# A change to a kernel

A Trainium2 kernel in raw Bass. Each change is traced through the code before it is run; then its result is given, and at the end why.

## The inputs

The reference program's inputs, by name, type and shape:

~~~text
x: float32 [16, 128, 128]
ctx_1024: float32 [16, 128, 128]
L0_attn_ln_gamma: float32 [128]
L0_attn_ln_beta: float32 [128]
L0_attn_w_qkv: float32 [3072, 128]
L0_attn_w_out: float32 [128, 1024]
L0_attn_b_out: float32 [128]
L0_ffn_w_gate: float32 [128, 8]
L0_ffn_c_fc: float32 [8, 128, 384]
L0_ffn_c_proj: float32 [8, 192, 128]
L1_attn_w_qkv: float32 [128, 3072]
L1_attn_w_out: float32 [1024, 128]
L1_attn_b_out: float32 [128]
L1_attn_ln_gamma: float32 [128]
L1_attn_ln_beta: float32 [128]
L1_xattn_Wq: float32 [128, 128]
L1_xattn_bq: float32 [128]
L1_xattn_Wk: float32 [128, 128]
L1_xattn_bk: float32 [128]
L1_xattn_Wv: float32 [128, 128]
L1_xattn_bv: float32 [128]
L1_xattn_Wo: float32 [128, 128]
L1_xattn_bo: float32 [128]
L1_ffn_wf: float32 [128, 128]
L1_ffn_uf: float32 [128, 128]
L1_ffn_bf: float32 [128]
L1_ffn_wi: float32 [128, 128]
L1_ffn_ui: float32 [128, 128]
L1_ffn_bi: float32 [128]
L1_ffn_wc: float32 [128, 128]
L1_ffn_uc: float32 [128, 128]
L1_ffn_bc: float32 [128]
L1_ffn_wo: float32 [128, 128]
L1_ffn_uo: float32 [128, 128]
L1_ffn_bo: float32 [128]
L1_ffn_in_c: float32 [128]
~~~

## The kernel

This version passes the check below. Parts that the changes do not touch are left out, as marked.

~~~python
import math
from contextlib import ExitStack, contextmanager
import numpy as np
import concourse.bass as bass
from concourse import mybir
FP32 = mybir.dt.float32
BF16 = mybir.dt.bfloat16
ALU = mybir.AluOpType
ACT = mybir.ActivationFunctionType
AX = mybir.AxisListType
P = 128
NB = 16
D = 128
SPAN = 512
BIG = 1e30
N_EXP = 8
CAPACITY = 512
D_FF = 384
HALF = D_FF // 2
@contextmanager
def stage_semaphores(nc, stage):
    taken = []
    def sem(name):
        taken.append(nc.alloc_semaphore(name=f"{stage}_{name}"))
        return taken[-1]
# ... lines 26 to 28 left out
def wait(eng, sem, value):
    if isinstance(value, int) and value <= 0:
        return
    eng.wait_ge(sem, value)
def exists(b):
    return not isinstance(b, int) or 0 <= b < NB
def spread(ap, shape):
    return ap.rearrange("p (n o) -> p n o", o=1).broadcast_to(shape)
# ... lines 37 to 50 left out
def linker(eng, sem, base=0, spare=None):
    count = [0]
    def link(ins):
        count[0] += 1
        ins.then_inc(sem, 1)
        wait_alone(eng, sem, base + count[0], spare)
    return link
def attention_stage(nc, kind, x_all, xin_all, consts, weights):
    rope = kind == "rope"
    heads = {"causal": 16, "plain": 32, "rope": 16}[kind]
# ... lines 61 to 78 stand in the diff
    def heads_of(g):
        if rope:
            return [(32 * g, 0, 4 * g + n) for n in range(4)]
        per = 128 // dh
        return [(dh * (g % per), 4 * (g // per) + n, (4 * (g // per) + n) * per + g % per)
                for n in range(4)]
    with ExitStack() as ctx:
        def sb(name, shape, dt=FP32):
            return ctx.enter_context(nc.sbuf_tensor(f"{kind}_{name}", shape, dt))
        def pb(name):
            return ctx.enter_context(nc.psum_tensor(f"{kind}_{name}", [P, SPAN], FP32))
        sem = ctx.enter_context(stage_semaphores(nc, kind))
        def pair(name, shape):
            return [sb(f"{name}{i}", shape) for i in range(2)]
        xin = pair("xin", [P, D])
        xT = pair("xT", [P, P])
        if rope:
            qT = pair("qT", [P, P])
            qr = pair("qr", [P, 2, P])
            kT = pair("kT", [P, 4, P])
# ... lines 99 to 110 stand in the diff
        z2 = pair("z2", [P, D])
        zt = sb("zt", [P, D])
# ... lines 113 to 120 left out
        ppt = [pb("ppt0"), pb("ppt1")]
        po = [pb("po0"), pb("po1")]
        made = {k: sem(f"made_{k}") for k in names}
# ... lines 124 to 138 stand in the diff
        stats_ready = sem("stats_ready")
        z2_ready = sem("z2_ready")
# ... lines 141 to 147 left out
        pool_started = sem("pool_started")
        def bank_free(eng, b, n):
# ... lines 150 to 161 stand in the diff
            for b in range(-2, 2):
                body(b, b % 2)
# ... lines 164 to 168 left out
        with nc.Block() as block:
            @block.tensor
            def _(pe):
                def scores(b, g, p, t):
                    if g == 0:
                        wait(pe, moved["q0"], b + 1)
# ... lines 175 to 189 left out
                    for n, (r, c, h) in enumerate(heads_of(g)):
                        mm = pe.matmul(s[:, n * P:(n + 1) * P], qT[p][r:r + dh, c * P:(c + 1) * P],
# ... lines 192 to 194 left out
                def item(k, b, p, bank):
                    m = pmm[bank]
                    if k == "xt":
                        wait(pe, xin_ready, b + 1)
                        mm = pe.transpose(m[:, 0:P], xin[p][:, :], consts["ident"])
                    elif k == "q0" and rope:
                        wait(pe, moved["xt"], b + 1)
                        pe.matmul(m[:, 0:P], weights["wq"], xT[p][:, :], start=True, stop=True)
                        mm = pe.matmul(m[:, P:2 * P], weights["wq_turned"], xT[p][:, :],
                                       start=True, stop=True)
                    elif k[0] in "qk":
                        wait(pe, moved["xt"], b + 1)
                        first = (0 if k[0] == "q" else inner) + int(k[1]) * SPAN
                        for n in range(4):
                            mm = pe.matmul(m[:, n * P:(n + 1) * P],
                                           weights["wqkv"][:, first + n * P:first + (n + 1) * P],
                                           xT[p][:, :], start=True, stop=True)
                    elif k[0] == "v":
# ... lines 213 to 228 stand in the diff
                                           start=c == 0, stop=c == inner // P - 1)
                    mm.then_inc(made[k], 1)
                def body(b, p):
                    for g in range(G):
                        t = b * G + g
                        bs = b + (g + 2) // G
                        if exists(bs):
                            scores(bs, (g + 2) % G, (p + (g + 2) // G) % 2, t + 2)
                        for n, (k, slot, off) in enumerate(ITEMS):
                            if slot == g and exists(b + off):
# ... lines 239 to 245 stand in the diff
                                                  prob[g % 2][:, n * P:(n + 1) * P],
                                                  consts["ident"])
                            mm.then_inc(prob_turned, 1)
# ... lines 249 to 268 stand in the diff
                m = pmm[bank]
                on_act = k not in ON_VECTOR
                wait(eng, made[k], b + 1)
                def copy(out, in_, scale=1.0):
                    if on_act:
                        return eng.activation(out, in_, ACT.Copy, scale=scale)
                    if scale == 1.0:
                        return eng.tensor_copy(out, in_)
                    return eng.tensor_scalar(out, in_, scale, None, ALU.mult)
                if k == "xt":
                    if kind == "causal":
                        ins = eng.tensor_scalar(xT[p][:, :], m[:, 0:P], weights["gamma_col"],
                                                weights["beta_col"], ALU.mult, ALU.add)
                    else:
                        ins = copy(xT[p][:, :], m[:, 0:P])
                elif k[0] == "q":
                    ins = copy(qT[p][:, int(k[1]) * SPAN:(int(k[1]) + 1) * SPAN], m[:, :], dh ** -0.5)
                elif k[0] == "k":
                    ins = copy(kT[p][:, int(k[1]) * SPAN:(int(k[1]) + 1) * SPAN], m[:, :])
                elif k[0] == "v":
# ... lines 289 to 297 stand in the diff
                act.preload_act_table(ACT.Exp)
                def body(b, p):
                    for g in range(G):
                        t = b * G + g
                        be, ge = b + (g + 1) // G, (g + 1) % G
                        if exists(be):
                            wait(act, max_ready, t + 2)
                            wait(act, prob_turned, t)
# ... lines 306 to 329 stand in the diff
                            wait(dve, scores_made, t + 3)
                            wait(dve, prob_ready, t - 1)
                            dve.tensor_reduce(negmax[:, gm % 4, :],
                                              psc[gm % 2][:, :].rearrange("p (h k) -> p h k", h=4),
                                              AX.X, ALU.max, negate=True).then_inc(max_ready, 1)
                        for n, (k, slot, off) in enumerate(ITEMS):
                            if slot != g or not exists(b + off) or k not in ON_VECTOR:
                                continue
                            bi, pi, m = b + off, (p + off) % 2, pmm[n % 2]
                            if k == "y":
                                wait(dve, made[k], bi + 1)
                                wait(dve, xres_ready, bi + 1)
                                dve.tensor_tensor(z[pi][:, :], m[:, 0:P],
                                                  weights["bout"] if kind == "plain" else xres[pi][:, :],
                                                  op=ALU.add).then_inc(moved[k], 1)
                            elif k == "q0" and rope:
                                wait(dve, made[k], bi + 1)
                                dve.scalar_tensor_tensor(qr[pi][:, 0, :], m[:, 0:P], weights["bq"],
                                                         consts["cos_q"], ALU.add, ALU.mult)\
                                   .then_inc(qr_ready, 1)
                                dve.scalar_tensor_tensor(qr[pi][:, 1, :], m[:, P:2 * P],
                                                         weights["bq_turned"], consts["sin_q"],
                                                         ALU.add, ALU.mult).then_inc(qr_ready, 1)
                                wait(dve, qr_ready, 2 * bi + 2)
                                dve.tensor_tensor(qT[pi][:, :], qr[pi][:, 0, :], qr[pi][:, 1, :],
# ... lines 355 to 380 stand in the diff
                            wait_alone(dve, zst_ready, b, dve_spare)
                            dve.bn_aggr(mv[:, 1 - p, :], st[:, 0, :]).then_inc(stats_ready, 1)
                        if kind == "plain" and g == 1 and exists(b - 2):
# ... lines 384 to 388 left out
            @block.gpsimd
# ... lines 390 to 395 stand in the diff
                    link(pool.tensor_scalar(zt[:, :], zz[p][:, :], stats[:, p, 0:1], None, ALU.subtract))
                    ins = pool.tensor_tensor(out, zt[:, :], rs[:, 0:1].broadcast_to([P, D]), op=ALU.mult)
                    if last:
                        ins.then_inc(last, 1)
# ... lines 400 to 402 left out
                def body(b, p):
                    if exists(b + 2):
                        wait_alone(pool, made["xt"], b + 1, pool_spare)
                        pool.tensor_copy(xin[p][:, :], xin_all[:, bass.ds((b + 2) * D, D)])\
                            .then_inc(xin_ready, 1)
                    if rope and exists(b + 1):
                        q = (p + 1) % 2
                        wait_alone(pool, pv_made, b * G, pool_spare)
                        pool.tensor_tensor(kT[q][:, :, :],
# ... lines 412 to 420 stand in the diff
                                           op=ALU.add).then_inc(xres_ready, 1)
                    elif exists(b):
                        pool.tensor_copy(xres[p][:, :], x_all[:, bass.ds(b * D, D)])\
                            .then_inc(xres_ready, 1)
                    if kind == "plain" and exists(b - 2):
# ... lines 426 to 443 left out
def layer_norm_all(nc, name, consts, z, x_all):
    with ExitStack() as ctx:
        def sem(n):
            return ctx.enter_context(nc.semaphore(f"{name}_ln_{n}"))
        st = ctx.enter_context(nc.sbuf_tensor(f"{name}_st", [P, NB, 6], FP32))
        mv = ctx.enter_context(nc.sbuf_tensor(f"{name}_mv", [P, NB, 2], FP32))
        rs = ctx.enter_context(nc.sbuf_tensor(f"{name}_rs", [P, 3, NB], FP32))
# ... lines 451 to 466 left out
            def _(pool):
                pool.wait_ge(variances, NB)
                link = linker(pool, step)
                link(pool.tensor_scalar(rs[:, 0, :], mv[:, :, 1], 1e-5, None, ALU.add))
                newton_rsqrt(pool, link, rs[:, 1, :], rs[:, 0, :], rs[:, 2, :],
                             consts["neg_half"][:, 0:NB])
def alignment_stage(nc, consts, x_all, ctx_all, ctxT_all):
    R1 = P + 1
    ctx = ExitStack()
    with ctx:
        sem = ctx.enter_context(stage_semaphores(nc, "dtw"))
        def sb(name, shape, where=ctx):
            return where.enter_context(nc.sbuf_tensor(f"dtw_{name}", shape, FP32))
# ... lines 480 to 482 left out
        with ExitStack() as part:
# ... lines 484 to 491 left out
            turn = [part.enter_context(nc.psum_tensor(f"dtw_turn{i}", [P, SPAN], FP32)) for i in range(4)]
            dist = [part.enter_context(nc.psum_tensor(f"dtw_dist{i}", [P, SPAN], FP32)) for i in range(4)]
# ... lines 494 to 561 left out
                def _(pool):
                    for c in range(4):
                        pool.wait_ge(s_ready, c + 1)
                        pool.tensor_tensor(chunk(sq, c), chunk(s, c), chunk(s, c), op=ALU.mult)\
                            .then_inc(sq_ready, 1)
                        pool.wait_ge(sq_ready, c + 1)
                        pool.tensor_tensor(chunk(sq, c), chunk(a, c), chunk(sq, c), op=ALU.subtract)\
                            .then_inc(r_ready, 1)
                @block.sync
                def _(sp):
                    for c in range(4):
                        sp.wait_ge(d_ready, c + 1)
                        sp.dma_start(dist_dram[4 * c:4 * c + 4].rearrange("b i j -> i b j"),
                                     chunk(a, c).rearrange("i (b j) -> i b j", b=4)).then_inc(d_stored, 16)
                    sp.wait_ge(d_stored, 64)
# ... lines 577 to 584 left out
                def _(sp):
                    sp.dma_start(rows[:, 1:R1, 1:R1], dist_dram).then_inc(d_loaded, 16)
                    sp.wait_ge(row_ready, P)
                    sp.wait_ge(edges, 3)
                    sp.dma_start(cost_dram.rearrange("b i j -> b (i j)"), cost[:, :])\
                      .then_inc(cost_stored, 16)
                    sp.wait_ge(cost_stored, 16)
# ... lines 592 to 624 left out
                def _(sp):
                    sp.dma_start(here[:, :, :], cost_dram[:, 1:R1, :].rearrange("b i j -> i b j"))\
                      .then_inc(cost_loaded, 16)
                    sp.wait_ge(jump_ready, 1)
                    sp.dma_start(jump_dram.rearrange("b i j -> i b j"),
                                 jump[:, :].rearrange("i (b j) -> i b j", b=NB)).then_inc(jump_stored, 16)
                    sp.wait_ge(jump_stored, 16)
                @block.scalar
                def _(act):
                    act.dma_start(above[:, :, :], cost_dram[:, 0:P, :].rearrange("b i j -> i b j"))\
                       .then_inc(cost_loaded, 16)
                    act.wait_ge(cost_loaded, 32)
                @block.gpsimd
                def _(pool):
                    pool.iota(col[:, :].rearrange("p (b j) -> p b j", b=NB), pattern=[[256, NB], [1, P]],
                              base=1, channel_multiplier=0,
                              allow_small_or_imprecise_dtypes=True).then_inc(col_ready, 1)
# ... lines 642 to 670 left out
                def _(sp):
                    sp.dma_start(table[:, :], jump_dram.rearrange("b i j -> b (i j)"))\
                      .then_inc(table_loaded, 16)
                @block.gpsimd
                def _(pool):
                    pool.iota(col_b[:, :], pattern=[[1, P]], base=1, channel_multiplier=256,
                              allow_small_or_imprecise_dtypes=True).then_inc(col_ready, 1)
# ... lines 678 to 706 left out
                def _(pe):
                    pe.matmul(hi_bank[:, 0:NB], enter[:, :], consts["ident"][0:NB, 0:NB], start=True,
                              stop=True).then_inc(hi_made, 1)
                    for c in range(4):
                        pe.wait_ge(path_ready, c + 1)
                        for m in range(4):
                            b = 4 * c + m
                            mm = pe.matmul(add[c][:, m * D:(m + 1) * D], junk[:, b * P:(b + 1) * P],
                                           ctx_all[:, b * D:(b + 1) * D], start=True, stop=True)
                        mm.then_inc(added, 1)
# ... lines 717 to 749 left out
        moved = ctx.enter_context(nc.semaphore(f"{name}_moved"))
        with nc.Block() as block:
            @block.tensor
            def _(pe):
                for b in range(NB):
                    mm = pe.transpose(banks[b // 4][:, b % 4 * P:(b % 4 + 1) * P],
                                      x_all[:, b * D:(b + 1) * D], consts["ident"])
                    if b % 4 == 3:
                        mm.then_inc(turned, 1)
            @block.scalar
            def _(act):
                for c in (0, 2):
                    act.wait_ge(turned, c + 1)
                    act.activation(xT_all[:, c * SPAN:(c + 1) * SPAN], banks[c][:, :], ACT.Copy)\
                       .then_inc(moved, 1)
            @block.vector
            def _(dve):
                for c in (1, 3):
                    dve.wait_ge(turned, c + 1)
                    dve.tensor_copy(xT_all[:, c * SPAN:(c + 1) * SPAN], banks[c][:, :]).then_inc(moved, 1)
def experts_stage(nc, consts, weights, x_all):
    with ExitStack() as ctx:
        sem = ctx.enter_context(stage_semaphores(nc, "moe"))
        def sb(name, shape, dt=FP32):
            return ctx.enter_context(nc.sbuf_tensor(f"moe_{name}", shape, dt))
# ... lines 775 to 779 left out
        with ExitStack() as part:
            def pb(name, shape, dt=FP32):
                return part.enter_context(nc.sbuf_tensor(f"gate_{name}", shape, dt))
            logits = part.enter_context(nc.psum_tensor("gate_logits", [P, SPAN], FP32))
# ... lines 784 to 799 left out
                def _(pe):
                    for b in range(NB):
                        mm = pe.matmul(logits[:, b * N_EXP:(b + 1) * N_EXP], xT[:, b * P:(b + 1) * P],
                                       weights["L0_ffn_w_gate"][:, :], start=True, stop=True)
                    mm.then_inc(logits_made, 1)
                    pe.wait_ge(shifted, 2)
                    pe.matmul(place[:, 0:GE], consts["before"], picks[:, :, :], start=True, stop=False)
                    pe.matmul(place[:, 0:GE], consts["ones"], before[:, :, :], start=False, stop=True)\
                      .then_inc(placed, 1)
                @block.scalar
                def _(act):
                    act.preload_act_table(ACT.Exp)
                    act.wait_ge(shifted, 1)
                    act.activation(e[:, :, :], e[:, :, :], ACT.Exp).then_inc(exped, 1)
# ... lines 814 to 850 left out
        with ExitStack() as part:
            up = [[part.enter_context(nc.psum_tensor(f"moe_{n}{u}", [P, SPAN], FP32)) for n in "ag"]
                  for u in range(3)]
            down = [part.enter_context(nc.psum_tensor(f"moe_down{e}", [P, SPAN], FP32)) for e in range(2)]
# ... lines 855 to 869 left out
            with nc.Block() as block:
# ... lines 871 to 904 left out
                def _(act):
                    act.preload_act_table(ACT.Silu)
                    def turn(c, pair, earlier, present):
                        k = c * PAIRS + pair
                        if present:
                            for u in range(3):
                                wait(act, unit_made, 3 * k + u + 1)
                                act.activation(act_a[u][:, :], up[u][0][:, :], ACT.Silu)\
                                   .then_inc(silu_ready, 1)
                    turns(act, turn)
                @block.vector
                def _(dve):
                    def turn(c, pair, earlier, present):
# ... lines 918 to 924 left out
                        if earlier:
                            before = (pair - 1) % PAIRS
                            cb = c if pair else c - 1
                            for e in range(2):
                                wait(dve, down_made, 2 * k - 1 + e)
                                for m in range(4):
# ... lines 931 to 935 left out
                                    dve.scalar_tensor_tensor(
                                        zb, down[e][:, m * D:(m + 1) * D],
                                        gate2[:, bass.ds(b * N_EXP + 2 * before + e, 1)], base,
                                        ALU.mult, ALU.add).then_inc(summed, 1)
                    turns(dve, turn)
        layer_norm_all(nc, "moe", consts, z, x_all)
def context_keys(nc, consts, weights, ctxT_all, turned, kT_all, v_all):
    with ExitStack() as ctx:
        sem = ctx.enter_context(stage_semaphores(nc, "keys"))
        k_banks = [[ctx.enter_context(nc.psum_tensor(f"keys_k{i}{n}", [P, SPAN], FP32)) for n in range(2)]
                   for i in range(2)]
# ... lines 947 to 953 stand in the diff
            def _(act):
                for n, name in enumerate(("L1_xattn_Wk", "L1_xattn_Wq")):
                    src = weights[name][:, :].rearrange("p (h s d) -> p h s d", h=16, s=2)
                    dst = turned[n].rearrange("p (h s d) -> p h s d", h=16, s=2)
# ... lines 958 to 966 stand in the diff
                    cols = ctxT_all[:, c * SPAN:(c + 1) * SPAN]
                    wait(pe, k_ready, c - 1)
# ... lines 969 to 974 left out
                    for m in range(4):
                        b = 4 * c + m
                        mm = pe.matmul(v_banks[c][:, m * P:(m + 1) * P], ctxT_all[:, b * P:(b + 1) * P],
# ... lines 978 to 980 left out
            def _(dve):
                def by_batch(t):
                    return t.rearrange("p (o j) -> p o j", o=1).broadcast_to([P, 4, P])
                for c in range(4):
                    dve.wait_ge(k_made, c + 1)
                    for n, (bias, table) in enumerate((("L1_xattn_bk", "cos"), ("L1_xattn_bk_turned", "sin"))):
                        dve.scalar_tensor_tensor(rot[c % 2][:, n, :].rearrange("p (b j) -> p b j", b=4),
                                                 k_banks[c % 2][n][:, :].rearrange("p (b j) -> p b j", b=4),
                                                 weights[bias], by_batch(consts[table]),
                                                 ALU.add, ALU.mult).then_inc(products, 1)
                    dve.wait_ge(products, 2 * c + 2)
                    dve.tensor_tensor(kT_all[:, c * SPAN:(c + 1) * SPAN], rot[c % 2][:, 0, :],
# ... lines 993 to 999 stand in the diff
def recurrent_stage(nc, consts, weights, x_all, xT):
    with ExitStack() as ctx:
        sem = ctx.enter_context(stage_semaphores(nc, "rnn"))
        def sb(name, shape):
            return ctx.enter_context(nc.sbuf_tensor(f"rnn_{name}", shape, FP32))
# ... lines 1005 to 1010 left out
        banks = [[ctx.enter_context(nc.psum_tensor(f"rnn_b{i}{n}", [P, SPAN], FP32)) for n in range(3)]
                 for i in range(2)]
        outs = [ctx.enter_context(nc.psum_tensor(f"rnn_o{i}", [P, SPAN], FP32)) for i in range(2)]
        gates_made, gates_ready, products, c_ready = sem("gates_made"), sem("gates_ready"), sem("products"), sem("c_ready")
# ... lines 1015 to 1017 left out
        with nc.Block() as block:
            @block.tensor
            def _(pe):
# ... lines 1021 to 1038 left out
                for c in range(4):
                    wait(pe, out_moved, c)
                    for m in range(4):
                        b = 4 * c + m
                        mm = pe.matmul(outs[1 - c % 2][:, m * D:(m + 1) * D], xT[:, b * P:(b + 1) * P],
# ... lines 1044 to 1094 left out
                    dve.tensor_tensor(z[:, c * SPAN:(c + 1) * SPAN], hidden[:, c * SPAN:(c + 1) * SPAN],
                                      x_all[:, c * SPAN:(c + 1) * SPAN], op=ALU.add).then_inc(z_ready, 1)
# ... lines 1097 to 1114 stand in the diff
        for name, n, _ in TURNED:
            raw[name] = ctx.enter_context(nc.sbuf_tensor(f"raw_{name}", [P, n * P], FP32))
        banks = [ctx.enter_context(nc.psum_tensor(f"turn{i}", [P, SPAN], FP32)) for i in range(8)]
# ... lines 1118 to 1140 stand in the diff
            def _(sp):
                sp.dma_start(x_all[:, :].rearrange("t (b d) -> t b d", b=NB),
                             dram["x"].rearrange("b t d -> t b d")).then_inc(x_loaded, 16)
# ... lines 1144 to 1159 stand in the diff
                                 consts["mask"].rearrange("p (o k) -> p o k", o=1)
                                 .broadcast_to([P, 4, P])).then_inc(bf_ready, 1)
# ... lines 1162 to 1165 left out
                             consts["neg_half"][:, 0:NB])
            @block.scalar
# ... lines 1168 to 1173 stand in the diff
                        out = out.rearrange("p (c n) -> p c n", c=8)
                    act.dma_start(out, dram[name].rearrange(how, **({"p": P} if "(c p)" in how else {}))).then_inc(rest_loaded, 16)
                for e in range(2):
                    act.dma_start(weights["proj_last"][64 * e:64 * e + 64, :]
                                  .rearrange("p (e d) -> p e d", d=P),
                                  dram["L0_ffn_c_proj"][e::2, P:HALF, :].rearrange("e p d -> p e d"))\
                       .then_inc(rest_loaded, 16)
# ... lines 1181 to 1192 left out
                for half in range(2):
                    name = ("L1_xattn_bq", "L1_xattn_bk")[half]
                    act.dma_start(weights[name + "_turned"],
                                  dram[name + "_turned"].rearrange("(p o) -> p o", o=1))\
                       .then_inc(rest_loaded, 16)
                for name in ROWS:
                    act.dma_start(weights[name], dram[name].rearrange("(o n) -> o n", o=1)
                                  .broadcast_to([P, P])).then_inc(rest_loaded, 16)
                for n, (_, src, dst) in enumerate(groups):
                    if n % 2 == 0:
                        act.wait_ge(turned, n + 1)
                        act.activation(dst, banks[n % 8][:, 0:len(src) * P], ACT.Copy)\
                           .then_inc(moved[0], 1)
                act.wait_ge(rest_loaded, 16 * n_rest)
# ... lines 1207 to 1214 stand in the diff
                        mm = pe.transpose(banks[n % 8][:, m * P:(m + 1) * P], s, consts["ident"])
                    mm.then_inc(turned, 1)
# ... lines 1217 to 1236 left out
def decoder(nc, dram, out, stages):
    with ExitStack() as ctx:
        def sb(name, shape, dt=FP32):
            return ctx.enter_context(nc.sbuf_tensor(name, shape, dt))
        x_all = sb("x_all", [P, NB * D])
        ctx_all = sb("ctx_all", [P, NB * D])
        ctxT_all = sb("ctxT_all", [P, NB * P])
        f32 = sb("const_f32_sb", [P, sum(CONST_COLS.values())])
        bf = sb("const_bf16_sb", [P, P + SPAN], BF16)
        consts = {"f32": f32[:, :], "ident_bf": bf[:, 0:P], "mask_bf": bf[:, P:]}
        at = 0
        for name, n in CONST_COLS.items():
            consts[name] = f32[:, at:at + n]
# ... lines 1250 to 1255 stand in the diff
        cols = sb("columns", [P, len(COLUMNS) + 2])
        for n, name in enumerate(COLUMNS + ["L1_xattn_bq_turned", "L1_xattn_bk_turned"]):
            weights[name] = cols[:, n:n + 1]
        rows = sb("rows", [P, len(ROWS) * P])
        for n, name in enumerate(ROWS):
            weights[name] = rows[:, n * P:(n + 1) * P]
        out_done = ctx.enter_context(nc.semaphore("out_done"))
        with nc.sbuf_tensor("xh_all", [P, NB * D], FP32) as xh_all:
# ... lines 1264 to 1274 left out
        if "D" in stages:
            attention_stage(nc, "plain", x_all, x_all, consts,
                            {"wqkv": weights["L1_attn_w_qkv"], "wo": weights["L1_attn_w_out"],
                             "bout": weights["L1_attn_b_out"], "gamma": weights["L1_attn_ln_gamma"],
                             "beta": weights["L1_attn_ln_beta"]})
# ... lines 1280 to 1293 stand in the diff
                recurrent_stage(nc, consts, weights, x_all, xT)
        with nc.Block() as block:
            @block.sync
            def _(sp):
                sp.dma_start(out.rearrange("b t d -> t b d"),
                             x_all[:, :].rearrange("t (b d) -> t b d", b=NB)).then_inc(out_done, 16)
                sp.wait_ge(out_done, 16)
# ... lines 1301 to 1316 left out
def kernel(**inputs):
# ... lines 1318 to 1326 left out
    dram, given = {}, {}
    for n, a in arrays.items():
        given[f"in_{n}_dram"] = a
        dram[n] = nc.dram_tensor(f"in_{n}_dram", a.shape, _mybir.dt.from_np(a.dtype),
# ... lines 1331 to 1336 left out
~~~

## The check

Each version is built for the chip and then run in the instruction-level simulator with its race detector on. The run must end, and the outputs must be finite and agree with the reference within bounds. A version can fail by a data race, a semaphore race, a deadlock, NaN or inf, wrong values, a read of memory that it has not written, or a refusal by the build. The simulator fills memory that was never written with NaN and refuses most reads of bytes that still belong to an earlier tile. The race detector takes semaphore waits and drains, with what follows from them, as order. Queue order serves between TensorE's matmuls and transposes, except in the row-tile case below; on another engine it does not order a compute instruction's write after an earlier compute instruction's read, whatever the distance. It also counts as data races, when nothing orders them, two engines on one PSUM bank and 32-partition quadrant, reads included; two matmuls from different row tiles of one tiling mode into one bank and quadrant; and two Pool instructions in which different Q7 cores both read or both write the same 16 partitions, the cores being counted from each operand's start partition. A wait on an engine's compute instruction covers its earlier compute instructions. Most reads of SBUF or PSUM bytes last written under another tensor's name are refused, padding included.

## Change 1, to the kernel above

~~~diff
--- before.py
+++ after.py
@@ -61,18 +61,20 @@
     dh = {"causal": 64, "plain": 32, "rope": 8}[kind]
     G = heads // 4
     rows = 128 // (4 if rope else 1)
-    dv = dh + 1
-    span = 14 if rope else 1
-    pitch = P if rope else dv
-    inner = heads * dh
+    dv = 32 if rope else dh
+    inner = heads * dv
+    per_chunk = P // dv
+    chunks = 4 // per_chunk
+    fills = SPAN // P // chunks
+    o_banks = G // fills
     last_post = 2 if kind == "plain" else 1
     if rope:
-        ITEMS = [("q0", 0, 1), ("o0", 1, -1), ("y", 2, -1), ("xt", 3, 2)]
+        ITEMS = [("q0", 0, 1), ("y", 2, -1), ("xt", 3, 2)]
     elif G == 4:
-        ITEMS = [("q0", 0, 1), ("k0", 0, 1), ("o0", 1, -1), ("o1", 1, -1), ("v0", 1, 1), ("y", 2, -1),
+        ITEMS = [("q0", 0, 1), ("k0", 0, 1), ("v0", 1, 1), ("y", 2, -1),
                  ("q1", 2, 1), ("k1", 2, 1), ("v1", 3, 1), ("xt", 3, 2)]
     else:
-        ITEMS = [("q0", 0, 1), ("k0", 1, 1), ("o0", 1, -1), ("o1", 2, -1), ("v0", 2, 1), ("y", 3, -1),
+        ITEMS = [("q0", 0, 1), ("k0", 1, 1), ("v0", 2, 1), ("y", 3, -1),
                  ("q1", 4, 1), ("k1", 5, 1), ("v1", 6, 1), ("xt", 7, 2)]
     names = [k for k, _, _ in ITEMS]
     ON_VECTOR = {"causal": ("y", "xt"), "plain": ("y",), "rope": ("y", "q0")}[kind]
@@ -99,12 +101,12 @@
         else:
             qT = pair("qT", [P, inner])
             kT = pair("kT", [P, inner])
-        v = pair("v", [P, heads + span - 1, dv])
+        v = pair("v", [P, heads, dv])
         prob = pair("prob", [P, SPAN])
         probT = pair("probT", [P, SPAN])
         negmax = sb("negmax", [P, 4, 4])
-        rsum = sb("rsum", [P, 2, 4])
-        o = pair("o", [P, inner])
+        total = sb("total", [P, 4, 4])
+        share = sb("share", [P, 4, 4])
         oT = sb("oT", [P, inner])
         xres = pair("xres", [P, D])
         z = pair("z", [P, D])
@@ -124,15 +126,16 @@
         moved = {k: sem(f"moved_{k}") for k in names}
         xin_ready = sem("xin_ready")
         kv_ready = sem("kv_ready")
-        ones_ready = sem("ones_ready")
+        zeros_ready = sem("zeros_ready")
         scores_made = sem("scores_made")
         max_ready = sem("max_ready")
         prob_ready = sem("prob_ready")
         prob_turned = sem("prob_turned")
         probT_ready = sem("probT_ready")
         pv_made = sem("pv_made")
-        rsum_ready = sem("rsum_ready")
-        o_ready = sem("o_ready")
+        share_ready = sem("share_ready")
+        norm_ready = sem("norm_ready")
+        o_moved = sem("o_moved")
         xres_ready = sem("xres_ready")
         z_ready = sem("z_ready")
         zst_ready = sem("zst_ready")
@@ -150,12 +153,12 @@
             at = n
             bb = b
             for _ in range(5 * len(ITEMS)):
-                at -= 2
+                at -= 1
                 if at < 0:
                     at += len(ITEMS)
                     bb = bb - 1
                 k, _, off = ITEMS[at]
-                if exists(bb + off):
+                if at % 2 == n % 2 and exists(bb + off):
                     wait(eng, moved[k], bb + off + 1)
                     return
         def bodies(eng, body):
@@ -213,16 +216,8 @@
                         first = 2 * inner + int(k[1]) * SPAN
                         mm = pe.matmul(m[:, :], xT[p][:, :], weights["wqkv"][:, first:first + SPAN],
                                        start=True, stop=True)
-                    elif k[0] == "o":
-                        wait(pe, o_ready, (b + 1) * G)
-                        first = int(k[1]) * SPAN
-                        for n in range(min(4, inner // P)):
-                            mm = pe.transpose(m[:, n * P:(n + 1) * P],
-                                              o[p][:, first + n * P:first + (n + 1) * P],
-                                              consts["ident"])
                     else:
-                        for k2 in [k2 for k2 in names if k2[0] == "o"]:
-                            wait(pe, moved[k2], b + 1)
+                        wait(pe, o_moved, (b + 1) * o_banks)
                         for c in range(inner // P):
                             mm = pe.matmul(m[:, 0:P], oT[:, c * P:(c + 1) * P],
                                            weights["wo"][:, c * P:(c + 1) * P],
@@ -239,7 +234,7 @@
                                 bank_free(pe, b, n)
                                 item(k, b + off, (p + off) % 2, n % 2)
                         if exists(b):
-                            wait(pe, prob_ready, t + 1)
+                            wait(pe, norm_ready, t + 1)
                             wait(pe, probT_ready, t - 1)
                             for n in range(4):
                                 mm = pe.transpose(ppt[g % 2][:, n * P:(n + 1) * P],
@@ -249,20 +244,22 @@
                         bv = b - (g == 0)
                         if exists(bv):
                             gv, pv = (g - 1) % G, (p + (g == 0)) % 2
-                            if gv == 0:
-                                wait(pe, ones_ready, 2)
-                            if rope:
+                            if rope and gv == 0:
                                 wait(pe, kv_ready, bv + 1)
+                                wait(pe, zeros_ready, 2)
                             elif gv == 0:
                                 wait(pe, moved["v0"], bv + 1)
-                            elif gv == G // 2:
+                            elif gv == G // 2 and not rope:
                                 wait(pe, moved["v1"], bv + 1)
                             wait(pe, probT_ready, t)
-                            wait(pe, o_ready, t - 2)
+                            if gv % fills == 0:
+                                wait(pe, o_moved, (bv - 1) * 2 + gv // fills + 1 if o_banks == 2 else bv - 1)
+                            bank = po[gv // fills if o_banks == 2 else pv]
                             for n, (_, _, h) in enumerate(heads_of(gv)):
-                                mm = pe.matmul(po[gv % 2][:, n * pitch:n * pitch + span * dv],
-                                               probT[gv % 2][:, n * P:(n + 1) * P],
-                                               v[pv][:, h:h + span, :], start=True, stop=True)
+                                r = n % per_chunk * dv
+                                c = gv % fills * chunks + n // per_chunk
+                                mm = pe.matmul(bank[r:r + dv, c * P:(c + 1) * P], v[pv][:, h, :],
+                                               probT[gv % 2][:, n * P:(n + 1) * P], start=True, stop=True)
                             mm.then_inc(pv_made, 1)
                 bodies(pe, body)
             def move_item(eng, k, b, p, bank):
@@ -289,9 +286,6 @@
                     nh = SPAN // dh
                     ins = copy(v[p][:, int(k[1]) * nh:(int(k[1]) + 1) * nh, 0:dh],
                                m[:, :].rearrange("p (h d) -> p h d", d=dh))
-                elif k[0] == "o":
-                    n = min(SPAN, inner)
-                    ins = copy(oT[:, int(k[1]) * SPAN:int(k[1]) * SPAN + n], m[:, 0:n])
                 ins.then_inc(moved[k], 1)
             @block.scalar
             def _(act):
@@ -306,24 +300,32 @@
                             for n in range(4):
                                 ins = act.activation(prob[ge % 2][:, n * P:(n + 1) * P],
                                                      psc[ge % 2][:, n * P:(n + 1) * P], ACT.Exp,
-                                                     bias=negmax[:, ge % 4, n:n + 1])
+                                                     bias=negmax[:, ge % 4, n:n + 1],
+                                                     accum_out=total[:, ge % 4, n:n + 1])
                             ins.then_inc(prob_ready, 1)
                         for n, (k, slot, off) in enumerate(ITEMS):
                             if slot == g and exists(b + off) and k not in ON_VECTOR:
                                 move_item(act, k, b + off, (p + off) % 2, n % 2)
+                        if exists(b):
+                            wait(act, prob_turned, t + 1)
+                            wait(act, pv_made, t - 1)
+                            act.activation(probT[g % 2][:, :], ppt[g % 2][:, :], ACT.Copy)\
+                               .then_inc(probT_ready, 1)
                 bodies(act, body)
             @block.vector
             def _(dve):
                 dve_spare = (dve.alloc_register("spare_dve_" + kind), dve_started)
                 dve.engine_nop().then_inc(dve_started, 1)
-                for i in range(2):
-                    if rope:
-                        dve.memset(v[i][:, heads:, :], 0.0).then_inc(ones_ready, 1)
-                    else:
-                        dve.memset(v[i][:, :, dh:dv], 1.0).then_inc(ones_ready, 1)
                 def body(b, p):
                     for g in range(G):
                         t = b * G + g
+                        if exists(b):
+                            wait(dve, prob_ready, t + 1)
+                            dve.reciprocal(share[:, g % 4, :], total[:, g % 4, :]).then_inc(share_ready, 1)
+                            wait(dve, share_ready, t + 1)
+                            pr = prob[g % 2][:, :].rearrange("p (h k) -> p h k", h=4)
+                            dve.tensor_tensor(pr, pr, spread(share[:, g % 4, :], [P, 4, P]), op=ALU.mult)\
+                               .then_inc(norm_ready, 1)
                         bm = b + (g + 2) // G
                         if exists(bm):
                             gm = (g + 2) % G
@@ -355,26 +357,14 @@
                                                   op=ALU.add).then_inc(moved[k], 1)
                             else:
                                 move_item(dve, k, bi, pi, n % 2)
-                        bv, gv, pv = b - (g == 0), (g - 1) % G, (p + (g == 0)) % 2
-                        o4 = po[gv % 2][:, 0:4 * pitch].rearrange("p (h d) -> p h d", d=pitch)
-                        if exists(bv):
-                            wait(dve, pv_made, t)
-                            dve.reciprocal(rsum[:, gv % 2, :], o4[:, :, dh]).then_inc(rsum_ready, 1)
-                        if exists(b):
-                            wait(dve, prob_turned, t + 1)
-                            wait(dve, pv_made, t - 1)
-                            dve.tensor_copy(probT[g % 2][:, :], ppt[g % 2][:, :])\
-                               .then_inc(probT_ready, 1)
-                        if exists(bv):
-                            wait(dve, rsum_ready, t)
-                            if rope:
-                                out = o[pv][:, 32 * gv:32 * gv + 32].rearrange("p (h d) -> p h d", d=dh)
-                            else:
-                                r, c0, _ = heads_of(gv)[0]
-                                out = o[pv][:, c0 * P:(c0 + 4) * P]\
-                                    .rearrange("p (c d) -> p c d", d=P)[:, :, r:r + dh]
-                            dve.tensor_tensor(out, o4[:, :, 0:dh], spread(rsum[:, gv % 2, :], [P, 4, dh]),
-                                              op=ALU.mult).then_inc(o_ready, 1)
+                        for half, at, back in ((0, fills + 1, 0), (1, 1, 1)) if o_banks == 2 else ((0, 1, 1),):
+                            if g == at and exists(b - back):
+                                bo = b - back
+                                wait(dve, pv_made, bo * G + (half + 1) * fills)
+                                wait(dve, made["y"], bo)
+                                dve.tensor_copy(oT[:, half * SPAN:(half + 1) * SPAN],
+                                                po[half if o_banks == 2 else (p + back) % 2][:, :])\
+                                   .then_inc(o_moved, 1)
                         if ("y", g, -1) in ITEMS and exists(b - 1):
                             wait(dve, moved["y"], b)
                             dve.bn_stats(st[:, 0, :], z[1 - p][:, :]).then_inc(zst_ready, 1)
@@ -390,6 +380,9 @@
             def _(pool):
                 pool_spare = (pool.alloc_register("spare_pool_" + kind), pool_started)
                 pool.engine_nop().then_inc(pool_started, 1)
+                if rope:
+                    for i in range(2):
+                        pool.memset(v[i][:, :, dh:dv], 0.0).then_inc(zeros_ready, 1)
                 def normalise(b, p, stats, zz, out, eps, link, last):
                     link(pool.tensor_scalar(rv[:, :], stats[:, p, 1:2], eps, None, ALU.add))
                     newton_rsqrt(pool, link, rs[:, :], rv[:, :], rt[:, :], consts["neg_half"][:, 0:1])
@@ -412,9 +405,9 @@
                                            consts["kT_all"][:, bass.ds((b + 1) * P, P)]
                                            .rearrange("p (o k) -> p o k", o=1).broadcast_to([P, 4, P]),
                                            spread(consts["block_of"], [P, 4, P]), op=ALU.mult)
-                        pool.tensor_copy(v[q][:, 0:heads, :],
-                                         consts["v_all"][:, bass.ds((b + 1) * heads * dv, heads * dv)]
-                                         .rearrange("p (h d) -> p h d", d=dv)).then_inc(kv_ready, 1)
+                        pool.tensor_copy(v[q][:, :, 0:dh],
+                                         consts["v_all"][:, bass.ds((b + 1) * P, P)]
+                                         .rearrange("p (h d) -> p h d", d=dh)).then_inc(kv_ready, 1)
                     if exists(b) and kind != "plain":
                         wait_alone(pool, moved["y"], b - 1, pool_spare)
                         pool.tensor_tensor(xres[p][:, :], x_all[:, bass.ds(b * D, D)], weights["bout"],
@@ -947,7 +940,7 @@
         v_banks = [ctx.enter_context(nc.psum_tensor(f"keys_v{i}", [P, SPAN], FP32)) for i in range(4)]
         rot = [ctx.enter_context(nc.sbuf_tensor(f"keys_rot{i}", [P, 2, SPAN], FP32)) for i in range(2)]
         swapped, k_made, v_made = sem("swapped"), sem("k_made"), sem("v_made")
-        products, k_ready, v_ready, ones = sem("products"), sem("k_ready"), sem("v_ready"), sem("ones")
+        products, k_ready, v_ready = sem("products"), sem("k_ready"), sem("v_ready")
         v4 = v_all[:, :].rearrange("p (b h d) -> p b h d", b=NB, h=16)
         with nc.Block() as block:
             @block.scalar
@@ -958,9 +951,6 @@
                     for half in range(2):
                         act.activation(dst[:, :, half, :], src[:, :, 1 - half, :], ACT.Copy)\
                            .then_inc(swapped, 1)
-            @block.gpsimd
-            def _(pool):
-                pool.memset(v4[:, :, :, 8:9], 1.0).then_inc(ones, 1)
             @block.tensor
             def _(pe):
                 for c in range(4):
@@ -993,7 +983,7 @@
                                       rot[c % 2][:, 1, :], op=ALU.add).then_inc(k_ready, 1)
                     dve.wait_ge(v_made, c + 1)
                     for m in range(4):
-                        dve.tensor_tensor(v4[:, 4 * c + m, :, 0:8],
+                        dve.tensor_tensor(v4[:, 4 * c + m, :, :],
                                           v_banks[c][:, m * P:(m + 1) * P].rearrange("p (h d) -> p h d", h=16),
                                           weights["L1_xattn_bv"].rearrange("p (h d) -> p h d", h=16),
                                           op=ALU.add).then_inc(v_ready, 1)
@@ -1097,18 +1087,17 @@
         layer_norm_all(nc, "rnn", consts, z, x_all)
 TURNED = [("L0_attn_w_qkv", 24, "rows"), ("L0_attn_w_out", 8, "cols"),
           ("L1_xattn_Wq", 1, "rows"), ("L1_xattn_Wk", 1, "rows"), ("L1_xattn_Wv", 1, "rows"),
-          ("L1_xattn_Wo", 1, "rows"),
+          ("L1_xattn_Wo", 4, "spread"),
           ("L1_ffn_wf", 1, "rows"), ("L1_ffn_wi", 1, "rows"), ("L1_ffn_wc", 1, "rows"),
           ("L1_ffn_wo", 1, "rows"), ("L1_ffn_uf", 1, "rows"), ("L1_ffn_ui", 1, "rows"),
           ("L1_ffn_uc", 1, "rows"), ("L1_ffn_uo", 1, "rows")]
-PLAIN = [("L1_attn_w_qkv", "p n -> p n", [P, 3072]), ("L1_attn_w_out", "(c p) n -> p c n", [P, 8 * P]),
+PLAIN = [("L1_attn_w_qkv", "p n -> p n", [P, 3072]),
          ("L0_ffn_w_gate", "p n -> p n", [P, N_EXP]), ("L0_ffn_c_fc", "e p n -> p e n", [P, N_EXP * D_FF])]
 COLUMNS = ["L0_attn_ln_gamma", "L0_attn_ln_beta", "L1_xattn_bq", "L1_xattn_bk", "L1_ffn_bf",
            "L1_ffn_bi", "L1_ffn_bc", "L1_ffn_in_c"]
 ROWS = ["L0_attn_b_out", "L1_attn_b_out", "L1_attn_ln_gamma", "L1_attn_ln_beta", "L1_xattn_bv",
         "L1_xattn_bo", "L1_ffn_bo"]
 def setup(nc, dram, sbuf, weights, consts, x_all, ctx_all, ctxT_all, xh_all):
-    blocks = []
     with ExitStack() as ctx:
         sem = ctx.enter_context(stage_semaphores(nc, "setup"))
         raw = {}
@@ -1118,23 +1107,26 @@
         st = ctx.enter_context(nc.sbuf_tensor("st0", [P, NB, 6], FP32))
         mv = ctx.enter_context(nc.sbuf_tensor("mv0", [P, NB, 2], FP32))
         rstd = ctx.enter_context(nc.sbuf_tensor("rstd0", [P, 3, NB], FP32))
+        wo_in = ctx.enter_context(nc.sbuf_tensor("wo_in", [P, P], FP32))
+        wo_loaded, wo_cleared = sem("wo_loaded"), sem("wo_cleared")
         loaded = {name: sem(f"loaded_{name}") for name, _, _ in TURNED}
+        count = {name: 16 for name in loaded} | {"L0_attn_w_out": 64, "L1_xattn_Wo": 1}
         x_loaded, ctx_loaded = sem("x_loaded"), sem("ctx_loaded")
         const_loaded, rest_loaded = sem("const_loaded"), sem("rest_loaded")
         turned = sem("turned")
         moved = [sem("moved_act"), sem("moved_dve")]
         stats, var_ready, bf_ready, xh_ready = sem("stats"), sem("var"), sem("bf"), sem("xh")
         pool_step = sem("pool_step")
-        n_rest = len(PLAIN) + len(COLUMNS) + len(ROWS) + 9
+        n_rest = len(PLAIN) + len(COLUMNS) + len(ROWS) + 16
         groups = []
         for name, n, _ in TURNED:
             for first in range(0, n, 4):
                 k = min(4, n - first)
-                groups.append((loaded[name], [raw[name][:, (first + m) * P:(first + m + 1) * P]
+                groups.append(((loaded[name], count[name]), [raw[name][:, (first + m) * P:(first + m + 1) * P]
                                               for m in range(k)],
                                weights[name][:, first * P:(first + k) * P]))
         for first in range(0, NB, 4):
-            groups.append((ctx_loaded, [ctx_all[:, (first + m) * P:(first + m + 1) * P] for m in range(4)],
+            groups.append(((ctx_loaded, 16), [ctx_all[:, (first + m) * P:(first + m + 1) * P] for m in range(4)],
                            ctxT_all[:, first * P:(first + 4) * P]))
         with nc.Block() as block:
             @block.sync
@@ -1144,16 +1136,33 @@
                 sp.dma_start(consts["f32"], dram["const_f32"]).then_inc(const_loaded, 16)
                 for name, n, how in TURNED:
                     src = dram[name]
+                    if how == "spread":
+                        sp.dma_start(wo_in[:, :], src).then_inc(wo_loaded, 16)
+                        continue
+                    if name == "L0_attn_w_out":
+                        src = src.rearrange("p (i n j d) -> p i j n d", n=4, j=2, d=64)
+                        dst = raw[name][:, :].rearrange("p (i j n d) -> p i j n d", n=4, j=2, d=64)
+                        for i in range(2):
+                            for j in range(2):
+                                sp.dma_start(dst[:, i, j], src[:, i, j]).then_inc(loaded[name], 16)
+                        continue
                     if how == "rows":
                         src = src.rearrange("(n p) d -> p n d", p=P)
                     else:
                         src = src.rearrange("p (n d) -> p n d", d=P)
                     sp.dma_start(raw[name][:, :].rearrange("p (n d) -> p n d", n=n), src)\
                       .then_inc(loaded[name], 16)
-                for s in loaded.values():
-                    sp.wait_ge(s, 16)
+                for name, s in loaded.items():
+                    sp.wait_ge(s, count[name])
             @block.gpsimd
             def _(pool):
+                wo = raw["L1_xattn_Wo"]
+                pool.memset(wo[:, :], 0.0).then_inc(wo_cleared, 1)
+                pool.wait_ge(wo_cleared, 1)
+                pool.wait_ge(wo_loaded, 16)
+                pool.tensor_copy(wo[:, :].rearrange("p (h d) -> p h d", d=32)[:, :, 0:8],
+                                 wo_in[:, :].rearrange("p (h d) -> p h d", d=8))\
+                    .then_inc(loaded["L1_xattn_Wo"], 1)
                 pool.wait_ge(const_loaded, 16)
                 pool.tensor_copy(consts["ident_bf"], consts["ident"]).then_inc(bf_ready, 1)
                 pool.tensor_copy(consts["mask_bf"].rearrange("p (n k) -> p n k", n=4),
@@ -1168,6 +1177,12 @@
             def _(act):
                 act.dma_start(ctx_all[:, :].rearrange("t (b d) -> t b d", b=NB),
                               dram["ctx_1024"].rearrange("b t d -> t b d")).then_inc(ctx_loaded, 16)
+                for n in range(4):
+                    for i in range(2):
+                        act.dma_start(weights["L1_attn_w_out"][32 * n:32 * n + 32, i * SPAN:(i + 1) * SPAN]
+                                      .rearrange("d (j m) -> d j m", m=D),
+                                      dram["L1_attn_w_out"][i * SPAN + n * P:i * SPAN + (n + 1) * P, :]
+                                      .rearrange("(j d) m -> d j m", j=4)).then_inc(rest_loaded, 16)
                 for name, how, shape in PLAIN:
                     out = weights[name][:, :]
                     if how != "p n -> p n":
@@ -1207,8 +1222,8 @@
             @block.tensor
             def _(pe):
                 pe.wait_ge(const_loaded, 16)
-                for n, (loaded_sem, src, _) in enumerate(groups):
-                    pe.wait_ge(loaded_sem, 16)
+                for n, ((loaded_sem, value), src, _) in enumerate(groups):
+                    pe.wait_ge(loaded_sem, value)
                     if n >= 8:
                         pe.wait_ge(moved[n % 2], n // 2 - 3)
                     for m, s in enumerate(src):
@@ -1250,6 +1265,7 @@
             at += n
         weights = {name: sb(f"w_{name}", [P, n * P]) for name, n, _ in TURNED}
         weights |= {name: sb(f"w_{name}", shape) for name, _, shape in PLAIN}
+        weights["L1_attn_w_out"] = sb("w_L1_attn_w_out", [P, 8 * D])
         weights["proj_first"] = sb("proj_first", [P, N_EXP * D])
         weights["fc_last"] = sb("fc_last", [P, N_EXP * P])
         weights["proj_last"] = sb("proj_last", [P, N_EXP // 2 * D])
@@ -1280,14 +1296,14 @@
         if "E" in stages:
             with ExitStack() as part:
                 kT_all = part.enter_context(nc.sbuf_tensor("kT_all", [P, NB * P], FP32))
-                v_all = part.enter_context(nc.sbuf_tensor("v_all", [P, NB * 16 * 9], FP32))
+                v_all = part.enter_context(nc.sbuf_tensor("v_all", [P, NB * D], FP32))
                 turned = part.enter_context(nc.sbuf_tensor("w_turned", [P, 2 * P], FP32))
                 context_keys(nc, consts, weights, ctxT_all, [turned[:, 0:P], turned[:, P:2 * P]],
                              kT_all, v_all)
                 attention_stage(nc, "rope", x_all, x_all, consts | {"kT_all": kT_all, "v_all": v_all},
                                 {"wq": weights["L1_xattn_Wq"][:, :], "wq_turned": turned[:, P:2 * P],
                                  "bq": weights["L1_xattn_bq"], "bq_turned": weights["L1_xattn_bq_turned"],
-                                 "wo": weights["L1_xattn_Wo"], "bout": weights["L1_xattn_bo"]})
+                                 "wo": weights["L1_xattn_Wo"][:, :], "bout": weights["L1_xattn_bo"]})
         if "F" in stages:
             with nc.sbuf_tensor("rnn_xT", [P, NB * P], FP32) as xT:
                 turn_all(nc, "rnn", consts, x_all, xT)
~~~

### Trace

1. Hunks in order.
 - Constants: `dv` becomes 32 for rope and `dh` otherwise. `inner`, `per_chunk`, `chunks`, `fills` and `o_banks` are derived from it. The `o` items leave `ITEMS`.
 - Buffers: `v` loses its ones column, `total`/`share` are added, and `o`/`rsum` go.
 - Semaphores: `zeros_ready`, `share_ready`, `norm_ready`, `o_moved` are added.
 - `bank_free` steps by one with a parity test.
 - PE: `y` waits `o_moved`; the transposes wait `norm_ready`; PV writes O transposed into `po`.
 - ACT: Exp gets `accum_out`, and ACT copies `ppt` to `probT`.
 - DVE: it normalises `prob` and copies `po` to `oT`.
 - Pool: zero padding of rope's `v`, and a narrower copy into it.
 - `context_keys`: the ones memset is gone and `v4` has width 8.
 - Setup: `L1_xattn_Wo` is spread to 512 columns, `L0_attn_w_out` comes by four DMAs, and `L1_attn_w_out` leaves `PLAIN` for eight ACT DMAs. `n_rest` takes `+ 16`. Group entries carry a wait value.
 - Decoder: `v_all` shrinks, and `w_L1_attn_w_out` is allocated apart.

2. Shapes. Causal: dv 64, per_chunk 2, chunks 2, fills 2, o_banks 2. Plain: 32, 4, 1, 4, 2. Rope: 32, 4, 1, 4, 1. PV output is `bank[r:r+dv, c*P:(c+1)*P]` with r in {0,64} or {0,32,64,96}, which are legal column tiles, and K is 128, so all are one row tile. Each matmul has start and stop, so a `first_mm` clearing the bits of a neighbour costs nothing: the PSUM page of the Trainium skill says that bits are cleared, not data.

3. Do the weights follow the new head order? Causal, g=1, n=3: head 7, r=64, c=1*2+1=3. The DMA puts source i,n,j,d at i,j,n,d: head 7 is i=0,n=3,j=1, position 256+192=448, chunk 3 row 64. Plain, g=5, n=2: head 16+8+1=25, chunk 1 of half 1, row 64; the ACT DMA with n=2, i=1, j=1 reads row 512+256+32=800=25*32. Rope: head 4g+n sits at (4g+n)*32 in the spread `wo`. All three agree.

4. Is `po` reused too early? For two banks PE waits `(bv-1)*2 + gv//fills + 1`. DVE increments `o_moved` at 2b+1 for half 0 and 2b+2 for half 1. For bv=3, half 0 waits 5, which is the copy of half 0 of block 2. Rope waits bv-1 on bank `pv`, meaning the copy of block bv-2 is done. Before its copy DVE waits `pv_made` bo*G+(half+1)*fills, the last fill of that bank, so no bank has two engines at once.

5. Is `oT` overwritten while `y` reads it? `wait(dve, made["y"], bo)` covers y of block bo-1. Causal half 0 copies at g=3, after y(b-1) at PE g=2. y of b-1 waits `o_moved` 2b, met by DVE's g=1 copy, whose `pv_made` comes from PE g=0. No cycle is seen.

6. Softmax chain for t=0, 5 and last: ACT's exp raises `prob_ready` to t+1 in its iteration t-1; DVE reciprocal and multiply follow, separated by `wait(dve, share_ready, t + 1)`; PE transposes on `norm_ready` t+1; ACT copies on `prob_turned` t+1. Exp of t+1 waits `prob_turned` t, so group t-1 in the same slot is already turned. `total` has four slots, freed by that same wait. ACT's `probT` write waits `pv_made` t-1, the last reader of that slot.

7. `bank_free`: rope has three items on banks 0,1,0. For q0, n=0, the search wraps to `xt` at index 2 of the previous body, parity 0. For y it skips to the earlier y. With eight and ten minus two items the parity holds through the wrap as well.

8. Rope's padding: Pool memsets `v[i][:, :, dh:dv]` and the copy fills 0:8; PE waits `kv_ready` and `zeros_ready` 2. Every byte of the stationary operand is written. In setup, the spread `wo` is cleared, waited on (`wo_cleared`), filled after `wo_loaded`, and raises its semaphore to 1, matching `count`. `L0_attn_w_out` gets 4*16=64, matching too.

9. Does `n_rest` match the DMAs that raise `rest_loaded`? Old: PLAIN 4 + COLUMNS 8 + ROWS 7 + 9 = 28. New: 3 + 8 + 7 + 16 = 34. The real number changes otherwise: the PLAIN loop issues one fewer, and `for n in range(4): for i in range(2)` issues eight more, so the change is +7, while the formula changes by -1+7 = +6. Some of the DMAs stand in omitted lines 1181 to 1192, but the diff does not touch those.

10. Could the old count have had slack? If 28 exceeded the real number, `act.wait_ge(rest_loaded, 16 * n_rest)` could never end, and the old version ends. If 28 were below it, the wait would already be loose in the passing version. So the old number was 28 exactly. The new number is 35, that is 560 increments, against a wait for 34*16 = 544.

11. What does a wait for 544 of 560 mean? All 35 DMAs go on one semaphore with no wait between them as printed. The DMA page of the Trainium skill says that engines finish independently, that completion is not FIFO per issuing engine, and that an intermediate value does not tell which bytes landed. So different subsets of the increments can satisfy this wait, and up to sixteen increments may come after it. Nothing printed later waits for them before the stage's semaphores are given back by `stage_semaphores` (its body is in omitted lines 26 to 28).

12. The consequence in data is that one of the weights, for instance a slice of `L1_attn_w_out` or a bias row, may be read by a later stage with no order after its DMA. That is a data race too, but it appears only at the read, in a later stage. The ambiguous wait lies in setup, ahead of every attention stage.

13. Weighing. The attention rewrite closes where printed. The one certain fault is the `+ 16` where 17 is needed. It cannot hang, since the wait is too low. The forecast is a semaphore race on `rest_loaded`, with a data race on a weight tile as the second possibility, and a pass only if the detector lets a partial count through.

Verdict before the run: it fails with a semaphore race (chance of passing: 6 in 100).

### Result

The version failed with a semaphore race.

~~~text
SemaphoreRace: Activation (I-371) waits for semaphore $120 setup_rest_loaded >= 544, which can be met by Activation (I-110) (incremented it to 16), Activation (I-111) (incremented it to 32), Activation (I-112) (incremented it to 48), Activation (I-113) (incremented it to 64), Activation (I-114) (incremented it to 80), Activation (I-115) (incremented it to 96), Activation (I-116) (incremented it to 112), Activation (I-117) (incremented it to 128), Activation (I-118) (incremented it to 144), Activation (I-119) (incremented it to 160), Activation (I-120) (incremented it to 176), Activation (I-121) (incremented it to 192), Activation (I-122) (incremented it to 208), Activation (I-123) (incremented it to 224), Activation (I-124) (incremented it to 240), Activation (I-125) (incremented it to 256), Activation (I-126) (incremented it to 272), Activation (I-127) (incremented it to 288), Activatio
~~~

## Trying a fix

Steps 9 to 11 found this fault. The message's `setup_rest_loaded >= 544` is their 34 * 16, and its Activation increments, I-110 at 16 upward by 16 until the message is cut, belong to the 35 DMAs. The repair must make `n_rest` 35, so the constant becomes 17.

~~~diff
--- before.py
+++ after.py
@@ -1118,5 +1118,5 @@
         stats, var_ready, bf_ready, xh_ready = sem("stats"), sem("var"), sem("bf"), sem("xh")
         pool_step = sem("pool_step")
-        n_rest = len(PLAIN) + len(COLUMNS) + len(ROWS) + 16
+        n_rest = len(PLAIN) + len(COLUMNS) + len(ROWS) + 17
         groups = []
         for name, n, _ in TURNED:
~~~

With 17 the wait asks for 560, which only all 35 DMAs together reach, so no subset can meet it. If the count of the left-out DMAs were too high, the wait would never end, but the old version fixes it at 28. The larger risk is a second fault in the rewritten attention stages, such as a `po` bank shared by two engines or a missing order on `prob`, which the setup race hid. Chance of passing: 72 in 100.

The patched version passed the check.

The run confirms that 17 closes the semaphore race and that the wait for 560 can end. No second fault showed in the simulator; the patched version was not run on a chip. The patch cures the fault: the wait now covers every DMA on `rest_loaded`. It adds no order beyond that and gives up no part of the change. The forecast rests the left-out DMAs on the old total of 28, an inference that the pass bears out.

## Why change 1 failed

The rule comes from the DMA page of the Trainium skill: an intermediate semaphore value does not tell which bytes have landed, and completion is not FIFO per issuing engine. Before the change the wait was safe because the formula's 28 equalled the DMAs issued, so only the full count could meet it.

A chip could be harmed too: a weight or bias slice might be read before it lands. Which slice, and whether it would come out wrong, is not run.

The trace in hindsight. The forecast was right, by the real cause. Steps 9 to 11 decided it, and they hold.

Step 9 could not count the DMAs in the left-out lines, and step 10 closed that gap by taking the old 28 as exact because the old kernel passes. The pass with `+ 17` bears out 35.

Step 12's second fault, a late read of a weight, would follow from the same short wait, and the patched version lacks it. Its pass also supports the closings of steps 2 to 8 in the simulator. Step 11's remark on giving back the semaphores leaned on the unseen body of `stage_semaphores` and was not needed.

To carry over. When a change adds or removes DMAs that share one completion semaphore, count the DMAs actually issued before and after, and compare that difference with the change in the constant that the wait multiplies by 16. A wait that is too low does not hang; it can pass while a transfer is still in flight.
